# Reordered start-up of a hand-synchronised BitLinear FFN kernel: finer weight, mask and bias loads, one mixing slice moved to another engine, new early PSUM bank map, and rescheduled quantisation, transposes and first steps

A Trainium2 kernel in raw Bass, reviewed for correctness before it was run.

## The reference

~~~python
import numpy as np
import jax
import jax.numpy as jnp
def _softmax(x, axis=-1):
    return jax.nn.softmax(x, axis=axis)
def _gelu(x):
    return jax.nn.gelu(x, approximate=True)
def _silu(x):
    return jax.nn.silu(x)
def _sigmoid(x):
    return jax.nn.sigmoid(x)
def _layernorm(x, axis=-1, eps=1e-05):
    m = jnp.mean(x, axis=axis, keepdims=True)
    v = jnp.var(x, axis=axis, keepdims=True)
    return (x - m) / jnp.sqrt(v + eps)
def _scatter_add(tgt, idx, src, axis=0):
    return tgt.at[idx].add(src)
def _segment_sum(src, seg, n):
    return jax.ops.segment_sum(src, seg, n)
kernel_name = 'mk_adaln_ffn_d1_seqx_r2_b1612b'
def setup_inputs(seed: int=0):
    np.random.seed(seed)
    _w = jnp.asarray
    def _rec_inputs():
        import jax
        import jax.numpy as jnp
        _rk = jax.random.key(seed)
        x = 7.22e-05 + 1 * jax.random.normal(jax.random.fold_in(_rk, 1), (2, 2048, 512), jnp.float32)
        _lenS = 2048 - jax.random.randint(jax.random.fold_in(_rk, 7), (2,), 0, max(1, 2048 // 4) + 1, jnp.int32)
        _lenS2 = 2048 - jax.random.randint(jax.random.fold_in(_rk, 8), (2,), 0, max(1, 2048 // 4) + 1, jnp.int32)
        cond_8 = jax.random.uniform(jax.random.fold_in(_rk, 11), (2, 8), jnp.float32, 0.0, 0.999837)
        return (x, cond_8)
    x, cond_8 = _rec_inputs()
    def _L0_cond_setup():
        import jax, jax.numpy as jnp
        import numpy as np
        key = jax.random.key(seed)
        k1, k2, k3, k4, k5 = jax.random.split(key, 5)
        B, N, T, O, G = (32, 128, 512, 512, 8)
        x = jax.random.normal(k1, (B, N, T), dtype=jnp.float32)
        y = jax.random.uniform(k2, (B, G), dtype=jnp.float32)
        weight = jax.random.normal(k3, (G, O, T), dtype=jnp.float32) * (1.0 / np.sqrt(T))
        mask = jax.random.uniform(k4, (O, T), dtype=jnp.float32)
        bias = jax.random.normal(k5, (O,), dtype=jnp.float32)
        return {'x': x, 'y': y, 'weight': weight, 'mask': mask, 'bias': bias}
    _L0_cond_all = _L0_cond_setup()
    _L0_cond_in = {k: v for k, v in _L0_cond_all.items() if k in ('weight', 'mask', 'bias')}
    del _L0_cond_all
    def _L0_ffn_setup():
        import jax, jax.numpy as jnp
        import numpy as np
        HIDDEN = 512
        INNER = 2048
        def _weight_quant(w):
            scale = 1.0 / jnp.clip(jnp.mean(jnp.abs(w)), 1e-05)
            wq = jnp.clip(jnp.round(w * scale), -1.0, 1.0) / scale
            return w + jax.lax.stop_gradient(wq - w)
        def _act_quant(x):
            scale = 127.0 / jnp.clip(jnp.max(jnp.abs(x), axis=-1, keepdims=True), 1e-05)
            xq = jnp.clip(jnp.round(x * scale), -128.0, 127.0) / scale
            return x + jax.lax.stop_gradient(xq - x)
        def _bitlinear(x, w):
            return jnp.einsum('bsi,oi->bso', _act_quant(x), _weight_quant(w))
        key = jax.random.key(seed)
        k0, k1, k2, k3 = jax.random.split(key, 4)
        x = jax.random.normal(k0, (4, 1024, HIDDEN), dtype=jnp.float32)
        w_gate = jax.random.normal(k1, (INNER, HIDDEN), dtype=jnp.float32) / np.sqrt(HIDDEN)
        w_up = jax.random.normal(k2, (INNER, HIDDEN), dtype=jnp.float32) / np.sqrt(HIDDEN)
        w_down = jax.random.normal(k3, (HIDDEN, INNER), dtype=jnp.float32) / np.sqrt(INNER)
        return {'x': x, 'w_gate': w_gate, 'w_up': w_up, 'w_down': w_down}
    _L0_ffn_all = _L0_ffn_setup()
    _L0_ffn_in = {k: v for k, v in _L0_ffn_all.items() if k in ('w_gate', 'w_up', 'w_down')}
    del _L0_ffn_all
    return {'x': x, 'cond_8': cond_8, 'L0_cond_weight': _L0_cond_in['weight'], 'L0_cond_mask': _L0_cond_in['mask'], 'L0_cond_bias': _L0_cond_in['bias'], 'L0_ffn_w_gate': _L0_ffn_in['w_gate'], 'L0_ffn_w_up': _L0_ffn_in['w_up'], 'L0_ffn_w_down': _L0_ffn_in['w_down']}
def reference(x, cond_8, L0_cond_weight, L0_cond_mask, L0_cond_bias, L0_ffn_w_gate, L0_ffn_w_up, L0_ffn_w_down):
    import jax
    import jax.numpy as jnp
    def _L0_cond_ref(x, y, weight, mask, bias):
        import jax, jax.numpy as jnp
        import numpy as np
        masked_w = weight * mask[None, :, :]
        w_bot = jnp.einsum('bg,got->bot', y, masked_w)
        return jnp.einsum('bnt,bot->bno', x, w_bot) + bias
    def _L0_ffn_ref(x, w_gate, w_up, w_down):
        import jax, jax.numpy as jnp
        import numpy as np
        HIDDEN = 512
        INNER = 2048
        def _weight_quant(w):
            scale = 1.0 / jnp.clip(jnp.mean(jnp.abs(w)), 1e-05)
            wq = jnp.clip(jnp.round(w * scale), -1.0, 1.0) / scale
            return w + jax.lax.stop_gradient(wq - w)
        def _act_quant(x):
            scale = 127.0 / jnp.clip(jnp.max(jnp.abs(x), axis=-1, keepdims=True), 1e-05)
            xq = jnp.clip(jnp.round(x * scale), -128.0, 127.0) / scale
            return x + jax.lax.stop_gradient(xq - x)
        def _bitlinear(x, w):
            return jnp.einsum('bsi,oi->bso', _act_quant(x), _weight_quant(w))
        gate = jax.nn.silu(_bitlinear(x, w_gate))
        up = _bitlinear(x, w_up)
        return _bitlinear(gate * up, w_down)
    x = x + _L0_ffn_ref(_L0_cond_ref(x, cond_8, L0_cond_weight, L0_cond_mask, L0_cond_bias), L0_ffn_w_gate, L0_ffn_w_up, L0_ffn_w_down)
    return x
_drawn_inputs = setup_inputs
def setup_inputs(seed=0):
    import zlib
    import numpy as np
    out = dict(_drawn_inputs(seed))
    spreads = {}
    factors = {}
    for name, (base, spread) in spreads.items():
        noise = np.random.default_rng([zlib.crc32(name.encode()), seed]).standard_normal(out[name].shape)
        drawn = base * np.exp(spread * noise) if base else spread * noise
        out[name] = jnp.asarray(drawn.astype(out[name].dtype))
    for name, factor in factors.items():
        out[name] = (out[name] * factor).astype(out[name].dtype)
    return out
~~~

## The kernel before

This version passed the check below.

~~~python
from contextlib import ExitStack
import concourse.bass as bass
from concourse import mybir
F32 = mybir.dt.float32
BF16 = mybir.dt.bfloat16
ALU = mybir.AluOpType
ACT = mybir.ActivationFunctionType
AX = mybir.AxisListType
P = 128
BATCH, SEQ, HID, INNER, G = 2, 2048, 512, 2048, 8
TILES = BATCH * SEQ // P
HALF = TILES // BATCH
KH = HID // P
CH = INNER // 512
KI = INNER // P
PIECES = 4
EARLY = 6
XSLOTS = 6
ROUND = 12582912.0
QMAX = 127.0
FLOOR = 1e-5
GATE, UP, DOWN, COND, TR = 0, 2, 4, 5, 6
def build(nc, xT, x, cond, wcond, mask, bias, w_gate, w_up, w_down, out):
    with ExitStack() as ctx:
        def sb(name, shape, dt):
            return ctx.enter_context(nc.sbuf_tensor(name, shape, dt))
        def sem(name):
            return ctx.enter_context(nc.semaphore(name))
        tern_gate = sb("tern_gate", [P, CH, KH, 512], BF16)
        tern_up = sb("tern_up", [P, CH, KH, 512], BF16)
        tern_down = sb("tern_down", [P, KI, HID], BF16)
        mask_sb = tern_down[:, 0:8, :].rearrange("p a n -> p (a n)").bitcast(F32).rearrange("p (k n) -> p k n", k=KH)
        w_bot = sb("w_bot", [P, BATCH, KH, HID], F32)
        qT = sb("qT", [P, HALF, KH, P], BF16)
        xT_sb = sb("xT_sb", [P, XSLOTS, KH, P], F32)
        wc = sb("wc", [P, KH, G, HID], F32)
        raw_up = wc[:, 0:2].rearrange("p k g n -> p (k g n)").rearrange("p (a n) -> p a n", a=PIECES)
        raw_down = wc[:, 2:4].rearrange("p k g n -> p (k g n)").rearrange("p (a n) -> p a n", a=PIECES)
        area = sb("area", [P, 8192], F32)
        raw_gate = area[:, :].rearrange("p (a n) -> p a n", a=PIECES)
        prod = area[:, 0:4096].rearrange("p (b n) -> p b n", b=2)
        q2 = area[:, 4096:5120].bitcast(BF16)
        q2T = area[:, 5120:6144].bitcast(BF16).rearrange("p (k n) -> p k n", k=KI)
        silu = area[:, 6144:7168].rearrange("p (b n) -> p b n", b=2)
        result = area[:, 7168:8192].rearrange("p (b n) -> p b n", b=2)
        x_res = sb("x_res", [P, 2, HID], F32)
        h_sb = sb("h_sb", [P, 2, HID], F32)
        q_sb = sb("q_sb", [P, 2, HID], BF16)
        bias_sb = sb("bias_sb", [P, HID], F32)
        cond_sb = sb("cond_sb", [P, BATCH * G], F32)
        ident = sb("ident", [P, P], BF16)
        abs_sum = sb("abs_sum", [P, 3, PIECES], F32)
        abs_all = sb("abs_all", [P, 3, PIECES], F32)
        w_mean = sb("w_mean", [P, 4], F32)
        w_inv = sb("w_inv", [P, 4], F32)
        h_max = sb("h_max", [P, 2], F32)
        h_now = sb("h_now", [P, 2], F32)
        h_unit = sb("h_unit", [P, TILES], F32)
        h_inv = sb("h_inv", [P, 2], F32)
        gate_unit = sb("gate_unit", [P, 2], F32)
        up_unit = sb("up_unit", [P, 2], F32)
        p_part = sb("p_part", [P, 2, CH], F32)
        p_max = sb("p_max", [P, 2], F32)
        p_guard = sb("p_guard", [P, 2], F32)
        p_unit = sb("p_unit", [P, 2], F32)
        p_inv = sb("p_inv", [P, 2], F32)
        p_scale = sb("p_scale", [P, 2], F32)
        out_unit = sb("out_unit", [P, 2], F32)
        ps = ctx.enter_context(nc.psum_tensor("ps", [P, 8, 512], F32))
        tr = [ps[:, TR + b, 0:256].bitcast(BF16) for b in range(2)]
        s_small = sem("s_small")
        s_mask = sem("s_mask")
        s_wc = [[sem(f"s_wc{k}_{i}") for i in range(2)] for k in range(KH)]
        s_raw = [[sem(f"s_raw{m}_{a}") for a in range(PIECES)] for m in range(3)]
        s_xT = [sem(f"s_xT{i}") for i in range(XSLOTS)]
        s_xres = [sem(f"s_xres{i}") for i in range(2)]
        s_store = [sem(f"s_store{i}") for i in range(2)]
        ident_zero = sem("ident_zero")
        ident_ready = sem("ident_ready")
        mix_term = sem("mix_term")
        w_bot0_ready = sem("w_bot0_ready")
        term_scaled = sem("term_scaled")
        tree_step = sem("tree_step")
        w_bot1_ready = sem("w_bot1_ready")
        abs_done = sem("abs_done")
        abs_all_done = sem("abs_all_done")
        mean_step = sem("mean_step")
        scaled = sem("scaled")
        clipped = sem("clipped")
        tern_done = sem("tern_done")
        cond_psum = sem("cond_psum")
        h_ready = sem("h_ready")
        h_col = sem("h_col")
        h_kept = sem("h_kept")
        h_rounded = sem("h_rounded")
        q_ready = sem("q_ready")
        qT_psum = sem("qT_psum")
        qT_ready = sem("qT_ready")
        gate_psum = sem("gate_psum")
        up_psum = sem("up_psum")
        units_ready = sem("units_ready")
        silu_ready = sem("silu_ready")
        prod_ready = sem("prod_ready")
        part_ready = sem("part_ready")
        p_col = sem("p_col")
        p_rounded = sem("p_rounded")
        q2_ready = sem("q2_ready")
        q2T_psum = sem("q2T_psum")
        q2T_ready = sem("q2T_ready")
        down_psum = sem("down_psum")
        result_ready = sem("result_ready")
        out_col = sem("out_col")
        raws = [raw_gate, raw_up, raw_down]
        terns = [tern_gate[:, :].rearrange("p c k n -> p c (k n)"), tern_up[:, :].rearrange("p c k n -> p c (k n)"),
                 tern_down[:, :].rearrange("p (a k) n -> p a (k n)", a=PIECES)]
        block = ctx.enter_context(nc.Block())
        @block.sync
        def _(sp):
            def load_xT(t):
                sp.dma_start(xT_sb[:, t % XSLOTS], xT[t]).then_inc(s_xT[t % XSLOTS], 16)
            def load_raw(m, src):
                for a in range(PIECES):
                    sp.dma_start(raws[m][:, a], src[a]).then_inc(s_raw[m][a], 16)
            sp.dma_start(cond_sb[:, :], cond.rearrange("b g -> (b g)").partition_broadcast(P)).then_inc(s_small, 16)
            sp.dma_start(bias_sb[:, :], bias.partition_broadcast(P)).then_inc(s_small, 16)
            for k in range(KH):
                for i in range(2):
                    sp.dma_start(wc[:, k, G // 2 * i:G // 2 * (i + 1)], wcond[k, :, G // 2 * i:G // 2 * (i + 1)]
                                 ).then_inc(s_wc[k][i], 16)
                if k == 0:
                    sp.dma_start(mask_sb, mask).then_inc(s_mask, 16)
                    for t in range(EARLY):
                        load_xT(t)
            load_raw(0, w_gate)
            for t in range(EARLY, EARLY + 3):
                sp.wait_ge(cond_psum, t - XSLOTS + 1)
                load_xT(t)
            sp.wait_ge(w_bot1_ready, 2)
            load_raw(1, w_up)
            for t in range(EARLY + 3, EARLY + 6):
                sp.wait_ge(cond_psum, t - XSLOTS + 1)
                load_xT(t)
            sp.wait_ge(w_bot1_ready, KH)
            load_raw(2, w_down)
            for t in range(EARLY + 6, HALF):
                sp.wait_ge(cond_psum, t - XSLOTS + 1)
                load_xT(t)
            for par in range(2):
                sp.wait_ge(cond_psum, 12 + par + 1)
                sp.dma_start(xT_sb[:, par], xT[HALF + par]).then_inc(s_xT[par], 16)
                sp.dma_start(x_res[:, par], x[par]).then_inc(s_xres[par], 16)
            def step(s, par, store, xres, more):
                if more:
                    sp.wait_ge(cond_psum, HALF + 1 + s)
                    sp.dma_start(xT_sb[:, par], xT[bass.ds(HALF + 2 + s, 1)].rearrange("a p k n -> (a p) k n")
                                 ).then_inc(s_xT[par], 16)
                if store:
                    sp.wait_ge(result_ready, s - 1)
                    sp.dma_start(out[bass.ds(s - 2, 1)].rearrange("a p n -> (a p) n"), result[:, par]
                                 ).then_inc(s_store[par], 16)
                if xres:
                    sp.dma_start(x_res[:, par], x[bass.ds(s, 1)].rearrange("a p n -> (a p) n")
                                 ).then_inc(s_xres[par], 16)
            step(0, 0, False, False, True)
            step(1, 1, False, False, True)
            with sp.Fori(2, 13, 2) as s:
                step(s, 0, True, True, True)
                step(s + 1, 1, True, True, True)
            with sp.Fori(14, TILES - 1, 2) as s:
                step(s, 0, True, True, False)
                step(s + 1, 1, True, True, False)
            step(TILES, 0, True, False, False)
            step(TILES + 1, 1, True, False, False)
            for par in range(2):
                sp.wait_ge(s_store[par], 16 * TILES // 2)
        @block.gpsimd
        def _(pool):
            nc.gpsimd.memset(ident[:, :], 0.0).then_inc(ident_zero, 1)
            pool.wait_ge(ident_zero, 1)
            nc.gpsimd.affine_select(out=ident[:, :], in_=ident[:, :], compare_op=ALU.not_equal, fill=1.0, base=0,
                                    pattern=[[-1, P]], channel_multiplier=1).then_inc(ident_ready, 1)
            for k in range(KH):
                pool.wait_ge(term_scaled, G * (k + 1))
                for i, n in enumerate((4, 2, 1)):
                    nc.gpsimd.tensor_tensor(wc[:, k, 0:n], wc[:, k, 0:n], wc[:, k, n:2 * n], ALU.add).then_inc(tree_step, 1)
                    pool.wait_ge(tree_step, 3 * k + i + 1)
                if k == 0:
                    pool.wait_ge(s_mask, 16)
                nc.gpsimd.tensor_tensor(w_bot[:, 1, k], wc[:, k, 0], mask_sb[:, k], ALU.mult).then_inc(w_bot1_ready, 1)
            for m in range(3):
                pool.wait_ge(abs_done, PIECES * (m + 1))
                nc.gpsimd.partition_all_reduce(abs_all[:, m], abs_sum[:, m], P, bass.bass_isa.ReduceOp.add
                                               ).then_inc(abs_all_done, 1)
                pool.wait_ge(mean_step, 3 * (m + 1))
                for a in range(PIECES):
                    nc.gpsimd.tensor_scalar(raws[m][:, a], raws[m][:, a], w_inv[:, m:m + 1], ROUND, ALU.mult, ALU.add
                                            ).then_inc(scaled, 1)
        @block.scalar
        def _(act):
            def abs_sum_piece(m, a):
                act.wait_ge(s_raw[m][a], 16)
                if m == 2 and a == 0:
                    act.wait_ge(w_bot0_ready, KH)
                    act.wait_ge(w_bot1_ready, KH)
                nc.scalar.activation(terns[m][:, a], raws[m][:, a], ACT.Abs, accum_out=abs_sum[:, m, a:a + 1]
                                     ).then_inc(abs_done, 1)
            def cond_round(t, par):
                act.wait_ge(h_col, 3 * t + 3)
                nc.scalar.activation(h_sb[:, par], h_sb[:, par], ACT.Copy, bias=ROUND, scale=h_inv[:, par:par + 1]
                                     ).then_inc(h_rounded, 1)
                act.wait_ge(h_rounded, t + 1)
                nc.scalar.activation(q_sb[:, par], h_sb[:, par], ACT.Copy, bias=-ROUND).then_inc(q_ready, 1)
            def cond_evacuate(t, slot, bank):
                act.wait_ge(qT_psum, t + 1)
                dst = qT[:, slot].rearrange("p k n -> p (k n)") if isinstance(slot, int) else \
                    qT[:, bass.ds(slot, 1)].rearrange("p a k n -> p (a k n)")
                nc.scalar.activation(dst, tr[bank], ACT.Copy).then_inc(qT_ready, 1)
            def step(s, par, front, back, cond_on, evac_q):
                def silu_chunk(c):
                    act.wait_ge(gate_psum, 4 * s + c + 1)
                    if c == 0:
                        act.wait_ge(units_ready, 2 * s + 1)
                    if not (isinstance(s, int) and s == 0 and c < 2):
                        act.wait_ge(prod_ready, 4 * s + c - 1)
                    nc.scalar.activation(silu[:, c % 2], ps[:, GATE + c % 2], ACT.Silu, scale=gate_unit[:, par:par + 1]
                                         ).then_inc(silu_ready, 1)
                def evacuate(c):
                    act.wait_ge(q2T_psum, 4 * s - 4 + c + 1)
                    nc.scalar.activation(q2T[:, 4 * c:4 * c + 4, :].rearrange("p k n -> p (k n)"), tr[c % 2], ACT.Copy
                                         ).then_inc(q2T_ready, 1)
                if front:
                    silu_chunk(0)
                    silu_chunk(1)
                if evac_q:
                    cond_evacuate(HALF - 1 + s, s - 1, 0)
                if front:
                    silu_chunk(2)
                if back:
                    evacuate(0)
                    evacuate(1)
                if front:
                    silu_chunk(3)
                if back:
                    evacuate(2)
                    evacuate(3)
                if front:
                    for half in range(2):
                        act.wait_ge(p_rounded, 2 * s + half + 1)
                        nc.scalar.activation(q2[:, 1024 * half:1024 * half + 1024],
                                             prod[:, par, 1024 * half:1024 * half + 1024], ACT.Copy, bias=-ROUND
                                             ).then_inc(q2_ready, 1)
                if cond_on:
                    cond_round(HALF + s, par)
            for k in range(KH):
                for g in range(G):
                    act.wait_ge(mix_term, G * k + g + 1)
                    nc.scalar.activation(wc[:, k, g], wc[:, k, g], ACT.Copy, scale=cond_sb[:, G + g:G + g + 1]
                                         ).then_inc(term_scaled, 1)
            for t in range(HALF):
                cond_round(t, t % 2)
                if t >= 1:
                    cond_evacuate(t - 1, t - 1, (t - 1) % 2)
                if t in (2, 3, 4, 5):
                    abs_sum_piece(0, t - 2)
                if t in (9, 10, 11, 12):
                    abs_sum_piece(1, t - 9)
                if t in (13, 14, 15):
                    abs_sum_piece(2, t - 13)
            cond_evacuate(HALF - 1, HALF - 1, (HALF - 1) % 2)
            abs_sum_piece(2, 3)
            step(0, 0, True, False, True, False)
            step(1, 1, True, True, True, True)
            with act.Fori(2, HALF - 1, 2) as s:
                step(s, 0, True, True, True, True)
                step(s + 1, 1, True, True, True, True)
            step(HALF, 0, True, True, False, True)
            step(HALF + 1, 1, True, True, False, False)
            with act.Fori(HALF + 2, TILES - 1, 2) as s:
                step(s, 0, True, True, False, False)
                step(s + 1, 1, True, True, False, False)
            step(TILES, 0, False, True, False, False)
        @block.vector
        def _(dve):
            def mix_slice(k):
                acc = w_bot[:, 0, k]
                for g in range(G):
                    if g % (G // 2) == 0:
                        dve.wait_ge(s_wc[k][g // (G // 2)], 16)
                    y = cond_sb[:, g:g + 1]
                    if g == 0:
                        nc.vector.tensor_scalar(acc, wc[:, k, g], y, None, ALU.mult).then_inc(mix_term, 1)
                    else:
                        nc.vector.scalar_tensor_tensor(out=acc, in0=wc[:, k, g], scalar=y, in1=acc,
                                                       op0=ALU.mult, op1=ALU.add).then_inc(mix_term, 1)
                    dve.wait_ge(mix_term, G * k + g + 1)
                if k == 0:
                    dve.wait_ge(s_mask, 16)
                nc.vector.tensor_tensor(acc, acc, mask_sb[:, k], ALU.mult).then_inc(w_bot0_ready, 1)
            def weight_mean(m):
                dve.wait_ge(abs_all_done, m + 1)
                nc.vector.tensor_reduce(w_mean[:, 3:4], abs_all[:, m], AX.X, ALU.add).then_inc(mean_step, 1)
                dve.wait_ge(mean_step, 3 * m + 1)
                nc.vector.tensor_scalar(w_mean[:, m:m + 1], w_mean[:, 3:4], 1.0 / (HID * INNER), FLOOR, ALU.mult, ALU.max
                                        ).then_inc(mean_step, 1)
                dve.wait_ge(mean_step, 3 * m + 2)
                nc.vector.reciprocal(w_inv[:, m:m + 1], w_mean[:, m:m + 1]).then_inc(mean_step, 1)
            def ternary_piece(m, a):
                n = PIECES * m + a
                dve.wait_ge(scaled, n + 1)
                nc.vector.tensor_scalar(terns[m][:, a], raws[m][:, a], -ROUND, 1.0, ALU.add, ALU.min).then_inc(clipped, 1)
                dve.wait_ge(clipped, n + 1)
                nc.vector.tensor_scalar(terns[m][:, a], terns[m][:, a], -1.0, None, ALU.max).then_inc(tern_done, 1)
            def cond_tile(t, par, bank):
                dve.wait_ge(cond_psum, t + 1)
                if not (isinstance(t, int) and t < 2):
                    dve.wait_ge(q_ready, t - 1)
                nc.vector.tensor_tensor(h_sb[:, par], ps[:, bank], bias_sb[:, :], ALU.add).then_inc(h_ready, 1)
                dve.wait_ge(h_ready, t + 1)
                nc.vector.tensor_reduce(h_max[:, par:par + 1], h_sb[:, par], AX.X, ALU.max, apply_absolute_value=True
                                        ).then_inc(h_col, 1)
                unit = h_unit[:, t:t + 1] if isinstance(t, int) else h_unit[:, bass.ds(t, 1)]
                dve.wait_ge(h_col, 3 * t + 1)
                nc.vector.tensor_scalar(h_now[:, par:par + 1], h_max[:, par:par + 1], FLOOR, 1.0 / QMAX, ALU.max, ALU.mult
                                        ).then_inc(h_col, 1)
                dve.wait_ge(h_col, 3 * t + 2)
                nc.vector.reciprocal(h_inv[:, par:par + 1], h_now[:, par:par + 1]).then_inc(h_col, 1)
                nc.vector.tensor_copy(unit, h_now[:, par:par + 1]).then_inc(h_kept, 1)
            def finish_out(t, par):
                dve.wait_ge(p_col, 5 * t + 3)
                nc.vector.tensor_scalar(out_unit[:, par:par + 1], p_unit[:, par:par + 1], w_mean[:, 2:3], None, ALU.mult
                                        ).then_inc(out_col, 1)
                dve.wait_ge(out_col, t + 1)
                dve.wait_ge(down_psum, t + 1)
                dve.wait_ge(s_xres[par], 8 * (t - par) + 16)
                if not (isinstance(t, int) and t < 2):
                    dve.wait_ge(s_store[par], 8 * (t - par))
                nc.vector.scalar_tensor_tensor(out=result[:, par], in0=ps[:, DOWN], scalar=out_unit[:, par:par + 1],
                                               in1=x_res[:, par], op0=ALU.mult, op1=ALU.add).then_inc(result_ready, 1)
            def front(s, par, cond_on, out_on, between=None):
                unit = h_unit[:, s:s + 1] if isinstance(s, int) else h_unit[:, bass.ds(s, 1)]
                dve.wait_ge(h_kept, s + 1)
                nc.vector.tensor_scalar(gate_unit[:, par:par + 1], unit, w_mean[:, 0:1], None, ALU.mult
                                        ).then_inc(units_ready, 1)
                nc.vector.tensor_scalar(up_unit[:, par:par + 1], unit, w_mean[:, 1:2], None, ALU.mult
                                        ).then_inc(units_ready, 1)
                for c in range(CH):
                    dve.wait_ge(silu_ready, 4 * s + c + 1)
                    dve.wait_ge(up_psum, 4 * s + c + 1)
                    if c == 0 and not (isinstance(s, int) and s < 2):
                        dve.wait_ge(q2_ready, 2 * s - 2)
                    cut = prod[:, par, 512 * c:512 * c + 512]
                    nc.vector.tensor_tensor(cut, ps[:, UP + c % 2], silu[:, c % 2], ALU.mult).then_inc(prod_ready, 1)
                    dve.wait_ge(prod_ready, 4 * s + c + 1)
                    nc.vector.tensor_reduce(p_part[:, par, c:c + 1], cut, AX.X, ALU.max, apply_absolute_value=True
                                            ).then_inc(part_ready, 1)
                    if c == 1 and out_on:
                        finish_out(s - 2, par)
                    if between and between(c):
                        between(c)()
                dve.wait_ge(part_ready, 4 * s + 4)
                nc.vector.tensor_reduce(p_max[:, par:par + 1], p_part[:, par], AX.X, ALU.max).then_inc(p_col, 1)
                dve.wait_ge(p_col, 5 * s + 1)
                dve.wait_ge(units_ready, 2 * s + 2)
                nc.vector.tensor_scalar(p_guard[:, par:par + 1], p_max[:, par:par + 1], up_unit[:, par:par + 1], FLOOR,
                                        ALU.mult, ALU.max).then_inc(p_col, 1)
                dve.wait_ge(p_col, 5 * s + 2)
                nc.vector.tensor_scalar(p_unit[:, par:par + 1], p_guard[:, par:par + 1], 1.0 / QMAX, None, ALU.mult
                                        ).then_inc(p_col, 1)
                dve.wait_ge(p_col, 5 * s + 3)
                nc.vector.reciprocal(p_inv[:, par:par + 1], p_unit[:, par:par + 1]).then_inc(p_col, 1)
                dve.wait_ge(p_col, 5 * s + 4)
                nc.vector.tensor_scalar(p_scale[:, par:par + 1], p_inv[:, par:par + 1], up_unit[:, par:par + 1], None,
                                        ALU.mult).then_inc(p_col, 1)
                dve.wait_ge(p_col, 5 * s + 5)
                for half in range(2):
                    cut = prod[:, par, 1024 * half:1024 * half + 1024]
                    nc.vector.tensor_scalar(cut, cut, p_scale[:, par:par + 1], ROUND, ALU.mult, ALU.add
                                            ).then_inc(p_rounded, 1)
                if cond_on:
                    cond_tile(HALF + s, par, COND)
            dve.wait_ge(s_small, 32)
            for k in range(KH):
                mix_slice(k)
            for t in range(HALF):
                cond_tile(t, t % 2, t % EARLY)
                if t == 6:
                    weight_mean(0)
                if t in (7, 8, 9, 10):
                    ternary_piece(0, t - 7)
                if t == 13:
                    weight_mean(1)
                if t in (14, 15):
                    ternary_piece(1, t - 14)
            ternary_piece(1, 2)
            ternary_piece(1, 3)
            dve.wait_ge(mean_step, 6)
            front(0, 0, True, False, {0: lambda: weight_mean(2), 2: lambda: ternary_piece(2, 0),
                                      3: lambda: ternary_piece(2, 1)}.get)
            front(1, 1, True, False, {0: lambda: ternary_piece(2, 2), 1: lambda: ternary_piece(2, 3)}.get)
            dve.wait_ge(mean_step, 9)
            for s in (2, 3):
                front(s, s % 2, True, True)
            with dve.Fori(4, HALF - 1, 2) as s:
                front(s, 0, True, True)
                front(s + 1, 1, True, True)
            with dve.Fori(HALF, TILES - 1, 2) as s:
                front(s, 0, False, True)
                front(s + 1, 1, False, True)
            finish_out(TILES - 2, 0)
            finish_out(TILES - 1, 1)
        @block.tensor
        def _(pe):
            def cond_products(t, slot, bank, ks):
                for k in ks:
                    ins = nc.tensor.matmul(ps[:, bank], xT_sb[:, slot, k], w_bot[:, 0 if isinstance(t, int) and t < HALF else 1, k],
                                           start=(k == 0), stop=(k == KH - 1))
                if ks[-1] == KH - 1:
                    ins.then_inc(cond_psum, 1)
            def cond_transposes(t, par, bank):
                pe.wait_ge(q_ready, t + 1)
                for k in range(KH):
                    ins = nc.tensor.transpose(tr[bank][:, P * k:P * k + P], q_sb[:, par, P * k:P * k + P], ident[:, :])
                ins.then_inc(qT_psum, 1)
            def step(s, par, front, back, cond_on, trans_q, slot=None):
                def chunk(c):
                    if not (isinstance(s, int) and s == 0 and c < 2):
                        pe.wait_ge(silu_ready, 4 * s + c - 1)
                        pe.wait_ge(prod_ready, 4 * s + c - 1)
                    if isinstance(s, int) and s == 0:
                        pe.wait_ge(tern_done, PIECES + c + 1)
                    for w, bank, done in ((tern_gate, GATE, gate_psum), (tern_up, UP, up_psum)):
                        for k in range(KH):
                            ins = nc.tensor.matmul(ps[:, bank + c % 2], tile(k), w[:, c, k], start=(k == 0), stop=(k == KH - 1))
                        ins.then_inc(done, 1)
                def tile(k):
                    if isinstance(s, int):
                        return qT[:, s % HALF, k]
                    return qT[:, bass.ds(slot, 1), k].rearrange("p a n -> p (a n)")
                def transposes(c):
                    if c == 0:
                        if trans_q:
                            pe.wait_ge(qT_ready, HALF + s)
                        pe.wait_ge(q2_ready, 2 * s - 1)
                    if c == 2:
                        pe.wait_ge(q2_ready, 2 * s)
                    for j in range(4):
                        n = P * (4 * c + j)
                        ins = nc.tensor.transpose(tr[c % 2][:, P * j:P * j + P], q2[:, n:n + P], ident[:, :])
                    ins.then_inc(q2T_psum, 1)
                def down(c):
                    if c == 0 and not (isinstance(s, int) and s == 1):
                        pe.wait_ge(result_ready, s - 1)
                    pe.wait_ge(q2T_ready, 4 * s - 4 + c + 1)
                    if isinstance(s, int) and s == 1:
                        pe.wait_ge(tern_done, 2 * PIECES + c + 1)
                    for j in range(4):
                        k = 4 * c + j
                        ins = nc.tensor.matmul(ps[:, DOWN], q2T[:, k], tern_down[:, k], start=(k == 0), stop=(k == KI - 1))
                    if c == 3:
                        ins.then_inc(down_psum, 1)
                if front:
                    pe.wait_ge(qT_ready, s + 1)
                    chunk(0)
                    chunk(1)
                if trans_q:
                    cond_transposes(HALF - 1 + s, 1 - par, 0)
                if front:
                    chunk(2)
                if back:
                    transposes(0)
                    transposes(1)
                if front:
                    chunk(3)
                if back:
                    down(0)
                    transposes(2)
                    down(1)
                    transposes(3)
                    down(2)
                if cond_on:
                    pe.wait_ge(s_xT[par], 64 + 8 * (s - par))
                    pe.wait_ge(h_ready, HALF + s)
                    cond_products(None, par, COND, range(KH))
                if back:
                    down(3)
            def early_products(k):
                pe.wait_ge(w_bot0_ready, k + 1)
                for t in range(EARLY):
                    if k == 0:
                        pe.wait_ge(s_xT[t], 16)
                    cond_products(t, t, t, [k])
            for k in range(KH):
                early_products(k)
            pe.wait_ge(ident_ready, 1)
            for t in range(HALF):
                u = t + EARLY
                if u < HALF:
                    pe.wait_ge(s_xT[u % XSLOTS], 16 * (u // XSLOTS + 1))
                    pe.wait_ge(h_ready, u - EARLY + 1)
                    cond_products(u, u % XSLOTS, u % EARLY, range(KH))
                if t >= 2:
                    pe.wait_ge(qT_ready, t - 1)
                cond_transposes(t, t % 2, t % 2)
            pe.wait_ge(h_ready, HALF)
            pe.wait_ge(w_bot1_ready, KH)
            step(0, 0, True, False, True, False)
            step(1, 1, True, True, True, True)
            with pe.Fori(2, HALF - 1, 2) as s:
                step(s, 0, True, True, True, True, slot=s)
                step(s + 1, 1, True, True, True, True, slot=s + 1)
            step(HALF, 0, True, True, False, True)
            step(HALF + 1, 1, True, True, False, False)
            with pe.Fori(HALF + 2, TILES - 1, 2) as s:
                step(s, 0, True, True, False, False, slot=s - HALF)
                step(s + 1, 1, True, True, False, False, slot=s - HALF + 1)
            step(TILES, 0, False, True, False, False)
def kernel(x, cond_8, L0_cond_weight, L0_cond_mask, L0_cond_bias, L0_ffn_w_gate, L0_ffn_w_up, L0_ffn_w_down):
    import numpy as np
    import concourse.bacc as bacc
    from concourse.bass_utils import run_bass_kernel_spmd
    def a(v):
        return np.ascontiguousarray(v)
    x = np.asarray(x)
    tiles = x.reshape(TILES, P, HID)
    arrays = {
        "xT": a(tiles.reshape(TILES, P, KH, P).transpose(0, 3, 2, 1)),
        "x": a(tiles),
        "cond": a(np.asarray(cond_8)),
        "wcond": a(np.asarray(L0_cond_weight).reshape(G, HID, KH, P).transpose(2, 3, 0, 1)),
        "mask": a(np.asarray(L0_cond_mask).reshape(HID, KH, P).transpose(2, 1, 0)),
        "bias": a(np.asarray(L0_cond_bias)),
        "w_gate": a(np.asarray(L0_ffn_w_gate).reshape(CH, 512, KH, P).transpose(0, 3, 2, 1).reshape(PIECES, P, 2048)),
        "w_up": a(np.asarray(L0_ffn_w_up).reshape(CH, 512, KH, P).transpose(0, 3, 2, 1).reshape(PIECES, P, 2048)),
        "w_down": a(np.asarray(L0_ffn_w_down).reshape(HID, PIECES, 4, P).transpose(1, 3, 2, 0).reshape(PIECES, P, 2048)),
    }
    nc = bacc.Bacc("TRN2", target_bir_lowering=False, num_devices=1)
    aps = {n: nc.dram_tensor(n, v.shape, mybir.dt.from_np(v.dtype), kind="ExternalInput").ap() for n, v in arrays.items()}
    out = nc.dram_tensor("out", (TILES, P, HID), F32, kind="ExternalOutput").ap()
    build(nc, *aps.values(), out)
    r = run_bass_kernel_spmd(nc, [arrays], core_ids=[0])
    return r.results[0]["out"].reshape(BATCH, SEQ, HID)
~~~

## The change

The change shortens the prologue before the steady FFN loop. Condition weights and the mask arrive in smaller pieces with their own semaphores, and the last slice of the batch-1 mixed weight is built on the Vector engine instead of GpSimd. Early tiles 12 to 15 use the DOWN and COND banks, so the gate and up matmuls of step 0 can start sooner. Weight statistics and ternary pieces are spread differently, the down-weight statistics move into step 0, and the transpose of tile 15 is folded into step 0.

~~~diff
--- before.py
+++ after.py
@@ -14,13 +14,16 @@
 CH = INNER // 512
 KI = INNER // P
 PIECES = 4
 EARLY = 6
+WC_CUTS = (4, 2, 2, 2)
 XSLOTS = 6
 ROUND = 12582912.0
 QMAX = 127.0
 FLOOR = 1e-5
 GATE, UP, DOWN, COND, TR = 0, 2, 4, 5, 6
+def early_bank(t):
+    return t % EARLY if t < 2 * EARLY else DOWN + t % 2
 def build(nc, xT, x, cond, wcond, mask, bias, w_gate, w_up, w_down, out):
     with ExitStack() as ctx:
         def sb(name, shape, dt):
             return ctx.enter_context(nc.sbuf_tensor(name, shape, dt))
@@ -68,10 +71,11 @@
         out_unit = sb("out_unit", [P, 2], F32)
         ps = ctx.enter_context(nc.psum_tensor("ps", [P, 8, 512], F32))
         tr = [ps[:, TR + b, 0:256].bitcast(BF16) for b in range(2)]
         s_small = sem("s_small")
-        s_mask = sem("s_mask")
-        s_wc = [[sem(f"s_wc{k}_{i}") for i in range(2)] for k in range(KH)]
+        s_bias = sem("s_bias")
+        s_mask = [sem(f"s_mask{k}") for k in range(KH)]
+        s_wc = [[sem(f"s_wc{k}_{i}") for i in range(WC_CUTS[k])] for k in range(KH)]
         s_raw = [[sem(f"s_raw{m}_{a}") for a in range(PIECES)] for m in range(3)]
         s_xT = [sem(f"s_xT{i}") for i in range(XSLOTS)]
         s_xres = [sem(f"s_xres{i}") for i in range(2)]
         s_store = [sem(f"s_store{i}") for i in range(2)]
@@ -81,8 +85,10 @@
         w_bot0_ready = sem("w_bot0_ready")
         term_scaled = sem("term_scaled")
         tree_step = sem("tree_step")
         w_bot1_ready = sem("w_bot1_ready")
+        tree3_step = sem("tree3_step")
+        w_bot1_last = sem("w_bot1_last")
         abs_done = sem("abs_done")
         abs_all_done = sem("abs_all_done")
         mean_step = sem("mean_step")
         scaled = sem("scaled")
@@ -121,17 +127,31 @@
             def load_raw(m, src):
                 for a in range(PIECES):
                     sp.dma_start(raws[m][:, a], src[a]).then_inc(s_raw[m][a], 16)
             sp.dma_start(cond_sb[:, :], cond.rearrange("b g -> (b g)").partition_broadcast(P)).then_inc(s_small, 16)
-            sp.dma_start(bias_sb[:, :], bias.partition_broadcast(P)).then_inc(s_small, 16)
-            for k in range(KH):
-                for i in range(2):
-                    sp.dma_start(wc[:, k, G // 2 * i:G // 2 * (i + 1)], wcond[k, :, G // 2 * i:G // 2 * (i + 1)]
-                                 ).then_inc(s_wc[k][i], 16)
-                if k == 0:
-                    sp.dma_start(mask_sb, mask).then_inc(s_mask, 16)
-                    for t in range(EARLY):
-                        load_xT(t)
+            def load_wc(k, i):
+                n = G // WC_CUTS[k]
+                sp.dma_start(wc[:, k, n * i:n * (i + 1)], wcond[k, :, n * i:n * (i + 1)]).then_inc(s_wc[k][i], 16)
+            def load_mask(k):
+                sp.dma_start(mask_sb[:, k], mask[:, k]).then_inc(s_mask[k], 16)
+            for i in range(3):
+                load_wc(0, i)
+            load_mask(0)
+            load_wc(0, 3)
+            sp.dma_start(bias_sb[:, :], bias.partition_broadcast(P)).then_inc(s_bias, 16)
+            load_wc(1, 0)
+            load_mask(1)
+            load_wc(1, 1)
+            for t in range(3):
+                load_xT(t)
+            load_wc(2, 0)
+            for t in range(3, EARLY):
+                load_xT(t)
+            load_mask(2)
+            load_wc(2, 1)
+            load_wc(3, 0)
+            load_mask(3)
+            load_wc(3, 1)
             load_raw(0, w_gate)
             for t in range(EARLY, EARLY + 3):
                 sp.wait_ge(cond_psum, t - XSLOTS + 1)
                 load_xT(t)
@@ -139,9 +159,10 @@
             load_raw(1, w_up)
             for t in range(EARLY + 3, EARLY + 6):
                 sp.wait_ge(cond_psum, t - XSLOTS + 1)
                 load_xT(t)
-            sp.wait_ge(w_bot1_ready, KH)
+            sp.wait_ge(w_bot1_ready, 3)
+            sp.wait_ge(w_bot1_last, 1)
             load_raw(2, w_down)
             for t in range(EARLY + 6, HALF):
                 sp.wait_ge(cond_psum, t - XSLOTS + 1)
                 load_xT(t)
@@ -178,15 +199,14 @@
             nc.gpsimd.memset(ident[:, :], 0.0).then_inc(ident_zero, 1)
             pool.wait_ge(ident_zero, 1)
             nc.gpsimd.affine_select(out=ident[:, :], in_=ident[:, :], compare_op=ALU.not_equal, fill=1.0, base=0,
                                     pattern=[[-1, P]], channel_multiplier=1).then_inc(ident_ready, 1)
-            for k in range(KH):
+            for k in range(KH - 1):
                 pool.wait_ge(term_scaled, G * (k + 1))
                 for i, n in enumerate((4, 2, 1)):
                     nc.gpsimd.tensor_tensor(wc[:, k, 0:n], wc[:, k, 0:n], wc[:, k, n:2 * n], ALU.add).then_inc(tree_step, 1)
                     pool.wait_ge(tree_step, 3 * k + i + 1)
-                if k == 0:
-                    pool.wait_ge(s_mask, 16)
+                pool.wait_ge(s_mask[k], 16)
                 nc.gpsimd.tensor_tensor(w_bot[:, 1, k], wc[:, k, 0], mask_sb[:, k], ALU.mult).then_inc(w_bot1_ready, 1)
             for m in range(3):
                 pool.wait_ge(abs_done, PIECES * (m + 1))
                 nc.gpsimd.partition_all_reduce(abs_all[:, m], abs_sum[:, m], P, bass.bass_isa.ReduceOp.add
@@ -200,9 +220,10 @@
             def abs_sum_piece(m, a):
                 act.wait_ge(s_raw[m][a], 16)
                 if m == 2 and a == 0:
                     act.wait_ge(w_bot0_ready, KH)
-                    act.wait_ge(w_bot1_ready, KH)
+                    act.wait_ge(w_bot1_ready, 3)
+                    act.wait_ge(w_bot1_last, 1)
                 nc.scalar.activation(terns[m][:, a], raws[m][:, a], ACT.Abs, accum_out=abs_sum[:, m, a:a + 1]
                                      ).then_inc(abs_done, 1)
             def cond_round(t, par):
                 act.wait_ge(h_col, 3 * t + 3)
@@ -231,16 +252,19 @@
                 if front:
                     silu_chunk(0)
                     silu_chunk(1)
                 if evac_q:
-                    cond_evacuate(HALF - 1 + s, s - 1, 0)
+                    cond_evacuate(HALF - 1 + s, HALF - 1 if isinstance(s, int) and s == 0 else s - 1, 0)
                 if front:
                     silu_chunk(2)
                 if back:
                     evacuate(0)
                     evacuate(1)
                 if front:
                     silu_chunk(3)
+                if isinstance(s, int) and s == 0:
+                    for a in range(PIECES):
+                        abs_sum_piece(2, a)
                 if back:
                     evacuate(2)
                     evacuate(3)
                 if front:
@@ -255,21 +279,21 @@
                 for g in range(G):
                     act.wait_ge(mix_term, G * k + g + 1)
                     nc.scalar.activation(wc[:, k, g], wc[:, k, g], ACT.Copy, scale=cond_sb[:, G + g:G + g + 1]
                                          ).then_inc(term_scaled, 1)
-            for t in range(HALF):
-                cond_round(t, t % 2)
-                if t >= 1:
-                    cond_evacuate(t - 1, t - 1, (t - 1) % 2)
-                if t in (2, 3, 4, 5):
-                    abs_sum_piece(0, t - 2)
-                if t in (9, 10, 11, 12):
-                    abs_sum_piece(1, t - 9)
-                if t in (13, 14, 15):
-                    abs_sum_piece(2, t - 13)
-            cond_evacuate(HALF - 1, HALF - 1, (HALF - 1) % 2)
-            abs_sum_piece(2, 3)
-            step(0, 0, True, False, True, False)
+            abs_sum_piece(0, 0)
+            cond_round(0, 0)
+            abs_sum_piece(0, 1)
+            cond_round(1, 1)
+            abs_sum_piece(0, 2)
+            abs_sum_piece(0, 3)
+            for t in range(HALF - 1):
+                cond_evacuate(t, t, t % 2)
+                if t + 2 < HALF:
+                    cond_round(t + 2, t % 2)
+                if t in (1, 3, 4, 5):
+                    abs_sum_piece(1, {1: 0, 3: 1, 4: 2, 5: 3}[t])
+            step(0, 0, True, False, True, True)
             step(1, 1, True, True, True, True)
             with act.Fori(2, HALF - 1, 2) as s:
                 step(s, 0, True, True, True, True)
                 step(s + 1, 1, True, True, True, True)
@@ -283,20 +307,26 @@
         def _(dve):
             def mix_slice(k):
                 acc = w_bot[:, 0, k]
                 for g in range(G):
-                    if g % (G // 2) == 0:
-                        dve.wait_ge(s_wc[k][g // (G // 2)], 16)
+                    if g % (G // WC_CUTS[k]) == 0:
+                        dve.wait_ge(s_wc[k][g // (G // WC_CUTS[k])], 16)
                     y = cond_sb[:, g:g + 1]
                     if g == 0:
                         nc.vector.tensor_scalar(acc, wc[:, k, g], y, None, ALU.mult).then_inc(mix_term, 1)
                     else:
                         nc.vector.scalar_tensor_tensor(out=acc, in0=wc[:, k, g], scalar=y, in1=acc,
                                                        op0=ALU.mult, op1=ALU.add).then_inc(mix_term, 1)
                     dve.wait_ge(mix_term, G * k + g + 1)
-                if k == 0:
-                    dve.wait_ge(s_mask, 16)
+                dve.wait_ge(s_mask[k], 16)
                 nc.vector.tensor_tensor(acc, acc, mask_sb[:, k], ALU.mult).then_inc(w_bot0_ready, 1)
+            def tree_slice_3():
+                k = KH - 1
+                dve.wait_ge(term_scaled, G * KH)
+                for i, n in enumerate((4, 2, 1)):
+                    nc.vector.tensor_tensor(wc[:, k, 0:n], wc[:, k, 0:n], wc[:, k, n:2 * n], ALU.add).then_inc(tree3_step, 1)
+                    dve.wait_ge(tree3_step, i + 1)
+                nc.vector.tensor_tensor(w_bot[:, 1, k], wc[:, k, 0], mask_sb[:, k], ALU.mult).then_inc(w_bot1_last, 1)
             def weight_mean(m):
                 dve.wait_ge(abs_all_done, m + 1)
                 nc.vector.tensor_reduce(w_mean[:, 3:4], abs_all[:, m], AX.X, ALU.add).then_inc(mean_step, 1)
                 dve.wait_ge(mean_step, 3 * m + 1)
@@ -377,27 +407,28 @@
                     nc.vector.tensor_scalar(cut, cut, p_scale[:, par:par + 1], ROUND, ALU.mult, ALU.add
                                             ).then_inc(p_rounded, 1)
                 if cond_on:
                     cond_tile(HALF + s, par, COND)
-            dve.wait_ge(s_small, 32)
+            dve.wait_ge(s_small, 16)
             for k in range(KH):
                 mix_slice(k)
+            dve.wait_ge(s_bias, 16)
             for t in range(HALF):
-                cond_tile(t, t % 2, t % EARLY)
-                if t == 6:
+                cond_tile(t, t % 2, early_bank(t))
+                if t == 1:
+                    tree_slice_3()
+                if t == 3:
                     weight_mean(0)
-                if t in (7, 8, 9, 10):
-                    ternary_piece(0, t - 7)
-                if t == 13:
+                for piece in {4: (0, 1), 5: (2,), 6: (3,)}.get(t, ()):
+                    ternary_piece(0, piece)
+                if t == 10:
                     weight_mean(1)
-                if t in (14, 15):
-                    ternary_piece(1, t - 14)
-            ternary_piece(1, 2)
-            ternary_piece(1, 3)
+                for piece in {11: (0,), 12: (1, 2), 13: (3,)}.get(t, ()):
+                    ternary_piece(1, piece)
             dve.wait_ge(mean_step, 6)
-            front(0, 0, True, False, {0: lambda: weight_mean(2), 2: lambda: ternary_piece(2, 0),
-                                      3: lambda: ternary_piece(2, 1)}.get)
-            front(1, 1, True, False, {0: lambda: ternary_piece(2, 2), 1: lambda: ternary_piece(2, 3)}.get)
+            front(0, 0, True, False)
+            weight_mean(2)
+            front(1, 1, True, False, {c: (lambda c=c: ternary_piece(2, c)) for c in range(PIECES)}.get)
             dve.wait_ge(mean_step, 9)
             for s in (2, 3):
                 front(s, s % 2, True, True)
             with dve.Fori(4, HALF - 1, 2) as s:
@@ -462,8 +493,10 @@
                     pe.wait_ge(qT_ready, s + 1)
                     chunk(0)
                     chunk(1)
                 if trans_q:
+                    if isinstance(s, int) and s < 2:
+                        pe.wait_ge(qT_ready, HALF - 1 + s)
                     cond_transposes(HALF - 1 + s, 1 - par, 0)
                 if front:
                     chunk(2)
                 if back:
@@ -477,8 +510,11 @@
                     down(1)
                     transposes(3)
                     down(2)
                 if cond_on:
+                    if isinstance(s, int) and s == 0:
+                        pe.wait_ge(w_bot1_ready, 3)
+                        pe.wait_ge(w_bot1_last, 1)
                     pe.wait_ge(s_xT[par], 64 + 8 * (s - par))
                     pe.wait_ge(h_ready, HALF + s)
                     cond_products(None, par, COND, range(KH))
                 if back:
@@ -491,20 +527,19 @@
                     cond_products(t, t, t, [k])
             for k in range(KH):
                 early_products(k)
             pe.wait_ge(ident_ready, 1)
-            for t in range(HALF):
-                u = t + EARLY
-                if u < HALF:
-                    pe.wait_ge(s_xT[u % XSLOTS], 16 * (u // XSLOTS + 1))
-                    pe.wait_ge(h_ready, u - EARLY + 1)
-                    cond_products(u, u % XSLOTS, u % EARLY, range(KH))
-                if t >= 2:
-                    pe.wait_ge(qT_ready, t - 1)
-                cond_transposes(t, t % 2, t % 2)
-            pe.wait_ge(h_ready, HALF)
-            pe.wait_ge(w_bot1_ready, KH)
-            step(0, 0, True, False, True, False)
+            after = {6: (0, 1), 7: (2, 3), 8: (4,), 9: (5,), 10: (6,), 11: (7, 8), 12: (9, 10), 13: (11,), 14: (12,), 15: (13, 14)}
+            for u in range(EARLY, HALF):
+                pe.wait_ge(s_xT[u % XSLOTS], 16 * (u // XSLOTS + 1))
+                pe.wait_ge(h_ready, max(t for t in range(u) if early_bank(t) == early_bank(u)) + 1)
+                cond_products(u, u % XSLOTS, early_bank(u), range(KH))
+                for t in after[u]:
+                    if t >= 2:
+                        pe.wait_ge(qT_ready, t - 1)
+                    cond_transposes(t, t % 2, t % 2)
+            pe.wait_ge(h_ready, 12)
+            step(0, 0, True, False, True, True)
             step(1, 1, True, True, True, True)
             with pe.Fori(2, HALF - 1, 2) as s:
                 step(s, 0, True, True, True, True, slot=s)
                 step(s + 1, 1, True, True, True, True, slot=s + 1)
~~~

## The check

The check is the build for the chip, then a run in the instruction-level simulator with its race detector on. The run must end, and the outputs must be finite and agree with the reference within bounds. The ways it can end:

A. it passes
B. a data race: two accesses to the same memory (SBUF, PSUM or DRAM) that nothing orders, a PSUM bank conflict among them
C. a semaphore race: a wait that different increments can meet, or an increment or clear that is not ordered with a wait and can change what the wait sees
D. deadlock or hang: instructions wait on each other for ever, whether the build finds the cycle, the simulator stops, or the run times out
E. NaN or inf turns up in an output or on the way
F. wrong values: finite, but they differ from the reference by more than the check allows
G. a read of memory that was never written or still holds another tile's data, or an access out of bounds
H. the build refuses the kernel: no space, an operand or instruction that the hardware rules do not allow, or a check of the builder such as low-precision accumulation
I. the chip stops the program with an error

## The review, before the run

**PSUM banks, highest risk.** `early_bank` puts tiles 0–11 in banks 0–5 twice, then tiles 12, 13, 14, 15 in banks 4, 5, 4, 5. The `max(...) + 1` wait evaluates to h_ready 1..6 for u=6..11, then 11, 12, 13, 14 for u=12..15. Each value is the Vector read of that bank's previous tenant.
- Step 0 writes banks 0–3, last held by tiles 6–9. `pe.wait_ge(h_ready, 12)` covers them.
- COND (bank 5) is rewritten after `h_ready, HALF + s` = 16.
- DOWN (bank 4, last tile 14) is first used in step 1, after that same wait.

**Transpose banks.** In the early loop, tile t waits `qT_ready, t - 1`, so tile t-2 has been evacuated.
- Tile 15 now goes into `tr[0]`, after tile 14. The added `qT_ready, HALF - 1 + s` gives 15, which is tile 14's evacuation.
- For s=1 the wait gives 16, so tile 15 is out before tile 16 enters `tr[0]`.
- Tile 15 reads `q_sb[:, 1 - par]` = parity 1, and ACT evacuates it to slot `HALF - 1`. Both are right.
- The ACT loop over `range(HALF - 1)` plus step 0 gives 16 evacuations in order, so later `HALF + s` counts still hold.

**q_sb and h_sb reuse.** `cond_evacuate(t)` waits `qT_psum` t+1 before `cond_round(t + 2)` rewrites the same parity. `cond_tile(t)` still waits `q_ready, t - 1`.

**Slice 3 on the Vector engine.** `tree_slice_3` waits `term_scaled, G * KH` = 32, which ACT reaches before any other ACT work. Every tree level waits on `tree3_step`. `mask_sb[:, 3]` was already awaited in `mix_slice(3)`. Consumers:
- `load_raw(2)` overwrites `wc[:, 2:4]` after w_bot1_ready 3 and w_bot1_last 1.
- `abs_sum_piece(2, 0)` overwrites the mask alias in `tern_down` after both counts and w_bot0_ready 4.
- PE waits for both before its first batch-1 product.
- `load_raw(1)` needs only slices 0 and 1, and w_bot1_ready 2 still means those.

**Loads.** The `WC_CUTS` pieces match the waits: two terms each for k=0, four for the others. Each mask slice has its own semaphore, which Vector awaits, and GpSimd too for slices 0 to 2. Bias is awaited through `s_bias` before `cond_tile(0)`. `s_small` now counts one DMA and is waited at 16. ACT's reads of `cond_sb` follow from `mix_term`.

**Deadlock trace.**
- `weight_mean(0)` after tile 3 needs the four gate sums; ACT issues these after rounding only tiles 0 and 1.
- `weight_mean(1)` after tile 10 needs ACT through its t=5 iteration, which needs only `cond_tile(7)`.
- In `after`, transposes of 7 and 8 follow product 11. Tile 8's rounding needs evacuation 6 and product 8, both already issued. Tiles 13 and 14 after u=15 need products 13 and 14.
- Step 0 chunks wait tern_done 5..8, complete by Vector t=13.
- ACT's four down sums follow `silu_chunk(3)` of step 0. `weight_mean(2)` follows front(0), which does not depend on those sums.
- In step 1, `down(c)` waits tern_done 9+c. Vector produces each after its product c. Chunk 3 precedes `down(0)` on PE, so no cycle closes.

**Aliases in `area`.** silu, prod and q2 overlay raw_gate. The first gate result requires tern_done 5, after all gate pieces were read.

**xT slots.** Loads of tiles 12–15 wait cond_psum 7–10, and tiles 16 and 17 wait 13 and 14. s_xT 0 and 1 then reach 64, matching PE.

**Build and numerics.** There are no new tensors and roughly 75 semaphores, against the 256 on the core, of which some are reserved. The tree order and the quantisation formulas are unchanged. The step guards use `isinstance(s, int)`, so loop registers are not compared.

The place that deserves the least trust is the step 0/step 1 handoff of `tr[0]` and the down-weight statistics; the counts above close it.

A 0.91, B 0.03, C 0.01, D 0.02, E 0.005, F 0.01, G 0.005, H 0.01, I 0.0
Forecast: A.

## The result

The version passed the check.

## Which parts matter

Each of these was run through the same check:

- the change without its part at lines 466 to 506 (from `cond_transposes(HALF - 1 + s, 1 - par, 0)`) of the kernel before: deadlocked ("DeadlockException: Deadlock detected! / simulate(): machine quiescent with 12 timeline(s) still parked — deadlock: /   core 0 I-1114: parked on SemWait { wait: SyncWait { sync_type: semaphore, id: 164, ant_name: Some("silu_ready"), wait_mode: sem_ge_imm, wait_value: Some(1), wait_reg: None }, receive_overhead_ns: 11 }")

## Why

The check passed. One further run, with the Tensor-engine part left at its old text, deadlocked. The rest below is counted from the code.

**Split count for the batch-1 weight.** GpSimd now runs `for k in range(KH - 1):`, so `w_bot1_ready` ends at 3. The fourth slice is signalled by `.then_inc(w_bot1_last, 1)` in `tree_slice_3`. Every waiter that asked for `KH` had to change: the sync engine before `load_raw(2, w_down)`, ScalarE before `abs_sum_piece(2, 0)`, and TensorE before its first batch-1 product. All three now wait for 3 and for 1.

The run with lines 466 to 506 left out shows what a missed waiter costs. There TensorE keeps `pe.wait_ge(w_bot1_ready, KH)`, placed after its early loop and before `step(0, ...)`. No code raises that semaphore above 3, so by count TensorE stops there.

ScalarE comes after its early loop to `silu_chunk(0)` and waits for `gate_psum` 1. TensorE's first increment of it is in step 0's `chunk(0)`, behind its blocked wait. VectorE in `front(0, ...)` waits for `silu_ready` 1, which ScalarE has not reached. The printed message names a wait for `silu_ready` at 1, which fits. The other parked waits are not printed, so TensorE's position is counted from the code.

**Banks of the early tiles.** `early_bank` gives tiles 12 to 15 banks 4, 5, 4, 5. The `max(...) + 1` wait yields 11, 12, 13, 14 for them, each the VectorE read of the bank's previous tile. Step 0 writes gate and up results into banks 0 to 3, last used by tiles 6 to 9, and `pe.wait_ge(h_ready, 12)` covers those.

Tile 15 may still be unread at that moment; tiles 12 to 14 have been read, because the transpose of tile 14 waited for `q_ready` 15. Bank 5 is protected by `pe.wait_ge(h_ready, HALF + s)` in step 0, which asks for 16. Bank 4 is first used as `DOWN` in step 1, behind the same wait in TensorE's order. With the old `t % EARLY` map kept everywhere beside the shortened wait of 12, step 0's `chunk(1)` would write bank 3 while tile 15 could be unread (not run).

**Transpose buffer 0.** Tile 15's transpose moved into step 0 and uses `tr[0]`, which tile 14 also uses. `pe.wait_ge(qT_ready, HALF - 1 + s)` gives 15, tile 14's evacuation. At step 1 it gives 16, tile 15's evacuation.

From step 2 on, the previous use of `tr[0]` is `transposes(2)` of the step before. That step's `down(2)` already waited for its evacuation through `q2T_ready`. Step 0 and its predecessor have no back half. At step 0 the transpose's other wait, `q_ready` 16, is met by a rounding that ScalarE issues before it evacuates tile 14, so without the new wait that overwrite would be unordered (not run alone). At step 1 `q_ready` 17 comes from a rounding that ScalarE issues after it evacuates tile 15, so there the new wait repeats an order already given by ScalarE's queue.

**Slot of tile 15.** `HALF - 1 if isinstance(s, int) and s == 0 else s - 1` sends it to slot 15. The old `s - 1` would have given -1 at step 0.

**Down-weight statistics.** ScalarE runs them after `silu_chunk(3)` of step 0, and VectorE calls `weight_mean(2)` after `front(0, ...)`. In step 1, `down(0)` follows `chunk(3)` on TensorE. VectorE can therefore finish all four products and ternary pieces while TensorE waits.

**Mask alias.** `mask_sb` lies in `tern_down`. `abs_sum_piece(2, 0)` overwrites it only after `w_bot0_ready` 4, `w_bot1_ready` 3 and `w_bot1_last` 1, which cover every reader.

The left-out run removed the new bank map on TensorE, the `qT_ready` wait and the split-count waits together. It stopped in a deadlock, so it does not show what any of them does alone. No run tests the load cuts or the ScalarE and VectorE order separately, and no timing is shown.

## On a chip

No run on a chip is shown, and neither is any gain in speed. The PSUM page of the Trainium skill says that two engines on one bank and quadrant at once raise a hardware error without being stalled, so on a chip the early bank map rests on the semaphore counts, `h_ready` for TensorE's writes and `cond_psum` for VectorE's reads. That those counts hold whatever the timing is read from the code.

## The review in hindsight

The review forecast a pass and was right. The step that decided it was listing consumers rather than producers: under slice 3 it names `load_raw(2)`, `abs_sum_piece(2, 0)` and TensorE, and finds each waiting for both counts. The left-out run fits this list, since TensorE's old text asks for a fourth increment that no longer exists, though that run left out other parts too. The review also worked out the `early_bank` waits as 11, 12, 13, 14 and found the later wait for 16 that guards banks 4 and 5.

One step is loose. It says ScalarE's iteration t=5 "needs only `cond_tile(7)`". That iteration also needs TensorE's transpose of tile 5, issued after product 9 by `after`, and the up weights, loaded after `w_bot1_ready` 2. Product 9 waits for `h_ready` 4, reached before `weight_mean(1)`, so the conclusion stands.

For `tr[0]` it gave steps 0 and 1. From step 2 on it left the order to unchanged code, where `down(2)` supplies it.

## What to carry to other kernels

When one producer of a counted semaphore moves to another engine, recount the final value and search every engine for waits on the old total. By count, one engine left at the old total stopped the whole kernel in the left-out run, and the wait printed in the deadlock message was on `silu_ready`, not on the semaphore whose count had changed. When a wait before a step is lowered, list which banks the step touches and find the later line that protects the banks still unread, because the Trainium skill's PSUM page says the chip does not stall such accesses.
